# A change to a kernel

A Trainium2 kernel in raw Bass. Each change is traced through the code before it is run; then its result is given, and at the end why.

## The inputs

The reference program's inputs, by name, type and shape:

~~~text
x: float32 [2, 1024, 256]
cond_256: float32 [2, 64]
L0_cond_q_right: float32 [4, 64]
L0_cond_spectral_gate: float32 [1, 1, 1, 64]
L1_cond_Wq: float32 [256, 256]
L1_cond_Wk: float32 [256, 256]
L1_cond_Wv: float32 [256, 256]
L1_cond_Wo: float32 [256, 256]
L1_cond_g1w: float32 [256, 64]
L1_cond_g1b: float32 [256]
L1_cond_b1w: float32 [256, 64]
L1_cond_b1b: float32 [256]
L1_cond_g2w: float32 [256, 64]
L1_cond_g2b: float32 [256]
L1_cond_b2w: float32 [256, 64]
L1_cond_b2b: float32 [256]
L1_cond_gate_w: float32 [1024, 256]
L1_cond_hid_w: float32 [1024, 256]
L1_cond_out_w: float32 [256, 1024]
~~~

## The kernel

This version passes the check below. Parts that the changes do not touch are left out, as marked.

~~~python
import concourse.bass as bass
from concourse import mybir
from contextlib import ExitStack
P = 128
BATCH, SEQ, D = 2, 1024, 256
HEADS, DH = 16, 16
HIDDEN = 1024
QUAT = D // 4
DT = 64
TOK = BATCH * SEQ
NT = TOK // P
CT = 4
CW = CT * P
NCH = NT // CT
BCH = NCH // BATCH
KT = D // P
GH = 4
NG = BATCH * HEADS // GH
LT = SEQ // P
HALF = 512
NHALF = SEQ // HALF
QT = HALF // P
VW = DH + 1
Q_PARTS = (0, 0, 1)
K_PARTS = (0, 1, 0)
PROD_ROWS = DH * len(K_PARTS)
ALL_ROWS = PROD_ROWS + 2
ROWS = 64
PAIRS = GH // 2
SLOTS = 3
EB = 3
PR = 8
LEAD = 10
# ... lines 34 to 39 left out
def build(nc, xt, cond, coef, wt, gwt, ft, out):
# ... lines 41 to 43 left out
    with ctx:
        def sb(name, shape, dt, scope=None):
            return (scope or ctx).enter_context(nc.sbuf_tensor(name, shape, dt))
        def sem(name):
            return ctx.enter_context(nc.semaphore(name))
        ident = sb("ident", [P, P], f32)
        x1 = sb("x1", [P, NT, D], f32)
        attn = sb("attn", [P, NT, D], f32)
        wo_hi, wo_lo = (sb(f"wo_{s}", [P, KT, D], f32r) for s in ("hi", "lo"))
        gb = sb("gb", [P, BATCH, 8], f32)
        sumsq = sb("sumsq", [P, 2, NT], f32)
        ms = sb("ms", [P, 2, NT], f32)
        inv_rms = sb("inv_rms", [P, 2, NT], f32)
        neg_half = sb("neg_half", [P, CT], f32)
        squares = sb("squares", [P, 2, D], bf16)
# ... lines 59 to 66 stand in the diff
        k_st = [sb(f"k_st{i}", [P, PAIRS, SEQ], f32r, scope_b) for i in range(SLOTS)]
        scope_p = ExitStack()
        cond_bc = sb("cond_bc", [P, BATCH, DT], f32, scope_p)
# ... lines 70 to 78 left out
        w_hi = sb("w_hi", [P, 3, KT, D], f32r, scope_p)
        w_lo = sb("w_lo", [P, 3, KT, D], f32r, scope_p)
        x_t = [sb(f"x_t{i}", [P, KT, CW], f32, scope_p) for i in range(2)]
        xs = [sb(f"xs{i}", [P, CT, D], f32, scope_p) for i in range(2)]
# ... lines 83 to 85 left out
        qk_rest = [sb(f"qk_rest{i}", [P, CW], f32, scope_p) for i in range(3)]
        qk_parts = [sb(f"qk_parts{i}", [P, 2, CW], f32r, scope_p) for i in range(4 + DIRECT)]
# ... lines 88 to 93 stand in the diff
        fo_hi = sb("fo_hi", [P, HT, D], f32r, scope_b)
# ... lines 95 to 101 stand in the diff
        scope_b.close()
        yn_hi += [sb(f"yn_hi{i}", [P, KT, CW], f32r) for i in range(BCH, NCH)]
        yn_lo += [sb(f"yn_lo{i}", [P, KT, CW], f32r) for i in range(BCH, NCH)]
        silu_g = [sb(f"silu_g{i}", [P, CW], f32) for i in range(2)]
        h_f = [sb(f"h_f{i}", [P, CW], f32) for i in range(2)]
        h_hi = [sb(f"h_hi{i}", [P, CW], f32r) for i in range(3)]
# ... lines 108 to 113 stand in the diff
        def plan_tile(key, bank):
            before[key] = bank_total[bank]
# ... lines 116 to 119 left out
        NSTEP = NG * NHALF * LT
        UNITS = NG * GH * LT
# ... lines 122 to 127 stand in the diff
        def head_rows(e, n):
            return slice(ROWS * e, ROWS * e + n)
# ... lines 130 to 139 stand in the diff
            first = HU + LEAD + 2 * step
# ... lines 141 to 154 stand in the diff
        e_no = {("S", 0, 0): 0, ("S", 0, 1): 1}
        for step in range(NSTEP):
            for item in ([("S", step, i) for i in (2, 3) if step <= WIDE] + side_items(step)
                         + [("S", step + 1, i) for i in range(2 if step < WIDE else GH) if step + 1 < NSTEP]):
                e_no[item] = len(e_no)
        wide_no = e_no["S", WIDE, 2]
        by_vector = [n for item, n in e_no.items() if n >= wide_no and item[0] != "S"]
        side_no = {}
        for item in [i for step in range(NSTEP) for i in side_items(step)]:
# ... lines 164 to 169 left out
        tail = [("L0", 3), ("SC", 3), ("QK", 0, 2), ("QK", 0, 3), ("xs_T", 2), ("V", 1, 0), ("V", 1, 1),
                ("QK", 1, 2), ("QK", 1, 3), ("xs_T", 3)] + qkv(2) + qkv(3)
        pending = [("pair", u, u + 1) for u in range(0, HU + LEAD, 2)]
        pending.insert((HU + T_AT) // 2, ("T", 0))
        paired = {("L0", 3), ("QK", 0, 2), ("QK", 0, 3), ("V", 1, 0), ("QK", 1, 2), ("xs_T", 3)}
        paired |= {(w, c, j) for c in range(2, NCH) for w, j in (("QK", 1), ("QK", 3), ("V", 1))}
# ... lines 176 to 185 stand in the diff
        qk_no = {tile: i for i, tile in enumerate(qk_tiles)}
        rest_no = {tile: i for i, tile in enumerate(tile for tile in qk_tiles if not direct(*tile))}
# ... lines 188 to 194 left out
        for step in prep:
# ... lines 196 to 203 left out
            elif step == ("item", ("T", 0)):
                plan_ring(("T", 0))
        prep_total = list(bank_total)
        last_use = {}
        for key, (n, _, _) in plan.items():
            if key[0] in ("QK", "V"):
# ... lines 210 to 219 stand in the diff
                n = step[1]
                if n < len(ffn_units):
                    plan_ring(("gate", n))
                    plan_ring(("hid", n))
# ... lines 224 to 230 stand in the diff
        w_loaded = [sem(f"w_loaded{i}") for i in range(2)]
        x_loaded = [sem(f"x_loaded{c}") for c in range(NCH)]
        f_loaded = sem("f_loaded")
        consts_ready = sem("consts_ready")
        tile_filled = sem("tile_filled")
# ... lines 236 to 255 left out
        stack_loaded = [sem(f"stack_loaded{i}") for i in range(SLOTS)]
        max_loaded = [sem(f"max_loaded{i}") for i in range(NHALF * SLOTS)]
# ... lines 258 to 263 left out
        side_filled = sem("side_filled")
        e_used = sem("e_used")
        v_used = sem("v_used")
        pv_done = sem("pv_done")
        o_copied = sem("o_copied")
# ... lines 269 to 275 stand in the diff
        x12_ready = sem("x12_ready")
        ys_ready = sem("ys_ready")
# ... lines 278 to 285 left out
        def wait_filled(eng, *key):
            eng.wait_ge(tile_filled, plan[key][0] + 1)
        def wait_evacuated(eng, *key):
            eng.wait_ge(evacuated[plan[key][1]], plan[key][2])
        def wait_bank(eng, *key):
            if before[key]:
                eng.wait_ge(evacuated[plan[key][1]], before[key])
        def bank_of(*key):
            return psum[:, plan[key][1], :]
        def free_sem(*key):
            return evacuated[plan[key][1]]
# ... lines 297 to 305 left out
        O_BANK = psum[:, 7, :]
# ... lines 307 to 309 left out
        def wait_h_used(eng, n):
            c, ht = ffn_units[n]
            if ht == HT - 1:
                wait_filled(eng, "out", c, CT - 1)
            else:
                eng.wait_ge(h_used, c * (HT - 1) + ht + 1)
# ... lines 316 to 322 stand in the diff
            else:
# ... lines 324 to 337 stand in the diff
        def wait_preparation(eng):
            wait_filled(eng, *last_use[NCH - 1][1])
            eng.wait_ge(parts_ready, len(rest_no))
            for j in range(4):
                wait_saved(eng, j, NCH - 1)
                wait_saved(eng, j, NCH - 2)
        block = ctx.enter_context(nc.Block())
        @block.sync
        def _(sp):
            sp.dma_start(qc[:, :], coef).then_inc(coef_loaded, 16)
            def load_x(c):
                sp.dma_start(x_t[c % 2][:, :, :], xt[c].rearrange("p (k t) -> p k t", k=KT)).then_inc(x_loaded[c], 16)
            load_x(1)
            sp.dma_start(gw[:, :, :], gwt).then_inc(cond_loaded, 16)
            sp.dma_start(cond_bc[:, :, :], cond.partition_broadcast(P)).then_inc(cond_loaded, 16)
            def copy_ones():
                for pair in range(PAIRS):
                    for c in range(BCH):
                        wait_evacuated(sp, "SEL", 1, pair, c)
                for i in range(1, SLOTS):
                    for e in range(2):
                        rows = slice(ROWS * e + PROD_ROWS, ROWS * e + ALL_ROWS)
# ... lines 360 to 370 left out
            def load_stack(g):
                b, hg = g // (NG // BATCH), g % (NG // BATCH)
                if g >= SLOTS:
                    sp.wait_ge(pv_done, (g - SLOTS + 1) * NHALF * LT)
                for j in (hg // 2 * 2, hg // 2 * 2 + 1):
                    for c in range(BCH):
                        wait_saved(sp, j, b * BCH + c)
                ch, tok = slice(hg * GH * DH, (hg + 1) * GH * DH), slice(b * SEQ, (b + 1) * SEQ)
                for w, (stack, parts) in enumerate(((q_st, Q_PARTS), (k_st, K_PARTS))):
                    for i, part in enumerate(parts):
                        src = scr_qk[w, part, ch, tok].rearrange("(p e d) t -> e d p t", e=2, d=DH)
                        for e in range(2):
                            row = ROWS * e + DH * i
                            sp.dma_start(stack[g % SLOTS][row:row + DH, :, :].bitcast(f32), src[e]
                                         ).then_inc(stack_loaded[g % SLOTS], 16)
            def load_max(n):
                slot, half = n // NHALF % SLOTS, n % NHALF
                sp.wait_ge(nmax_split, n + 1)
                sp.dma_start(scr_max[n].rearrange("a r l -> r a l"), nmax_t[:, :, :].bitcast(f32)).then_inc(nmax_saved, 16)
                sp.wait_ge(nmax_saved, 16 * (n + 1))
                src = scr_max[n].rearrange("a (e p t) l -> e a p (t l)", e=2, p=PAIRS)
                for e in range(2):
# ... lines 393 to 398 stand in the diff
                    wait_filled(sp, "L0", rest[0], 1)
                    load_x(rest[0] + 2)
                elif what == "QK":
                    save_parts(*rest)
                    if rest == (1, 1):
                        load_stack(1)
                elif step == ("item", ("pair", 0, 1)):
                    copy_ones()
# ... lines 407 to 418 stand in the diff
                rows = slice((c % BCH) * CW + first * P, (c % BCH) * CW + last * P)
                sp.dma_start(out[c // BCH, rows, :].rearrange("(t p) d -> p t d", p=P),
                             attn[:, c * CT + first:c * CT + last, :]).then_inc(stored, 16)
# ... lines 422 to 425 left out
            sp.wait_ge(stored, 16 * (NCH - 1 + CT))
        @block.gpsimd
        def _(pool):
# ... lines 429 to 438 left out
            nc.gpsimd.memset(v_sb[:, :, :, DH:VW], 1.0).then_inc(consts_ready, 1)
# ... lines 440 to 461 left out
            def split_maxima(n):
                wait_e_used(pool, "T", n)
# ... lines 464 to 467 left out
                nc.gpsimd.tensor_tensor(nmax_t[:, 1, :], nmax_raw[:, :], nmax_t[:, 0, :].bitcast(f32),
                                        ALU.subtract).then_inc(nmax_split, 1)
            for step in prep:
# ... lines 471 to 477 left out
                elif step == ("item", ("T", 0)):
                    split_maxima(0)
                elif step[0] == "QK" and not direct(*step[1:]):
                    c, j = step[1:]
                    n = rest_no[c, j]
                    wait_evacuated(pool, "QK", c, j)
# ... lines 484 to 498 stand in the diff
                    n = fw_steps[step]
                    pool.wait_ge(f_loaded, 16 * (n // 2 + 1))
                    nc.gpsimd.tensor_copy(fw_dst(n, 0), f_raw[:, n % 2, :]).then_inc(fw_hi_ready, 1)
                    pool.wait_ge(fw_hi_ready, n + 1)
# ... lines 503 to 520 stand in the diff
                elif step[0] == "WO" and step[2] == 1:
                    c = step[1]
                    for pair in range(2):
                        wait_evacuated(pool, "WO", c, pair)
                    add_residuals(c)
                elif step[0] == "y_T":
                    low_part2(step[1], step[2])
                elif step[0] == "F" and 1 <= step[1] <= len(ffn_units):
                    n = step[1] - 1
                    pool.wait_ge(h_hi_ready, n + 1)
                    nc.gpsimd.tensor_tensor(h_lo[n % 3][:, :], h_f[n % 2][:, :], h_hi[n % 3][:, :].bitcast(f32),
                                            ALU.subtract).then_inc(h_lo_ready, 1)
        @block.scalar
        def _(act):
# ... lines 535 to 573 left out
            def copy_maxima(n, src):
                if n:
                    act.wait_ge(nmax_split, n)
                return nc.scalar.activation(nmax_raw[:, :], src[0:HU, 0:P], ACT.Copy)
            for step in prep:
                what, rest = step[0], step[1:]
                if what == "W":
                    act.wait_ge(w_loaded[rest[0]], 16)
                    for i in (2 * rest[0], 2 * rest[0] + 1):
                        dst = w_hi[:, i, :, :] if i < 3 else wo_hi[:, :, :]
# ... lines 584 to 586 left out
                elif what == "SEL" and rest[0] == 0:
                    _, pair, c = rest
# ... lines 589 to 591 left out
                elif what == "SC" and rest[0] >= DVE_CHUNKS:
# ... lines 593 to 597 left out
                    for i in range(CT):
                        n = c * CT + i
                        last = nc.scalar.activation(xs[c % 2][:, i, :], x1[:, n, :], ACT.Copy,
# ... lines 601 to 614 left out
                elif what == "V":
# ... lines 616 to 620 left out
                    nc.scalar.activation(v_sb[:, t:t + 2, :, 0:DH],
                                         bank_of("V", c, pair).rearrange("p (t h d) -> p t h d", t=2, d=DH),
                                         ACT.Copy).then_inc(free_sem("V", c, pair), 1)
# ... lines 624 to 634 stand in the diff
                    act.wait_ge(pv_done, LT * (o + 1))
# ... lines 636 to 648 stand in the diff
                for h in range(GH if s < NSTEP else 0):
                    if s and s % LT == 0 and h == PAIRS and s < WIDE:
                        copy_o_bank(s // LT - 1, 0)
                    e, pair = HEAD_ORDER[h]
                    act.wait_ge(scores_filled[e], PAIRS * s + pair + 1)
                    if s >= PR // GH and h == 0:
                        act.wait_ge(pv_done, s - PR // GH + 1)
                    nc.scalar.activation(prob[(GH * s + h) % PR][:, :], e_bank("S", s, h), ACT.Exp
                                         ).then_inc(e_used, 1)
# ... lines 658 to 661 left out
                if s in fw_loads:
# ... lines 663 to 665 left out
                    act.dma_start(f_raw[:, :, :].rearrange("p a n -> p (a n)"), ft[:, r, :]).then_inc(f_loaded, 16)
            def high_hidden(n):
                wait_evacuated(act, "hid", n)
                if n >= 3:
                    wait_h_used(act, n - 3)
# ... lines 671 to 684 stand in the diff
                        sum_squares(1, c * CT + 2 * pair + i, attn[:, c * CT + 2 * pair + i, :])
                elif what == "y_T":
                    norm_affine(1, *rest)
                elif what == "F":
                    n = rest[0]
                    if n < len(ffn_units):
# ... lines 691 to 693 left out
                        nc.scalar.activation(silu_g[n % 2][:, :], bank_of("gate", n), ACT.Silu
                                             ).then_inc(free_sem("gate", n), 1)
# ... lines 696 to 698 left out
        def _(dve):
            steps = [0]
            def link(ins):
                steps[0] += 1
                ins.then_inc(vector_step, 1)
# ... lines 704 to 709 left out
            for pair in range(PAIRS):
                heads = ident[:, 2 * DH * pair:2 * DH * (pair + 1)].rearrange("p (e d) -> p e d", e=2).unsqueeze(2)
                for w, parts in enumerate((Q_PARTS, K_PARTS)):
                    for part in range(2):
                        at = [i for i, x in enumerate(parts) if x == part]
                        dst = sel[:, pair, w, part, :].rearrange("p (e i d) -> p e i d", e=2, d=DH)
# ... lines 716 to 730 left out
            for k, (a, b, op) in enumerate(((1, 2, ALU.add), (3, 2, ALU.subtract), (1, 3, ALU.subtract),
                                            (2, 1, ALU.subtract))):
                last = nc.vector.tensor_tensor(tmp[:, :, k:k + 1], r(a), r(b), op)
# ... lines 734 to 749 left out
            for b in range(BATCH):
# ... lines 751 to 753 left out
                last = nc.vector.tensor_tensor(gb[:, b, :], gb[:, b, :], qc[:, 7:15], ALU.add)
# ... lines 755 to 759 left out
            def scale_tokens(norm, c, src, dst, ready):
                dve.wait_ge(inv_ready, NCH * norm + c + 1)
                for i in range(CT):
                    n = c * CT + i
                    last = nc.vector.tensor_scalar(dst[:, i, :], src[:, n, :], inv_rms[:, norm, n:n + 1], None,
                                                   ALU.mult)
                last.then_inc(ready, 1)
            def copy_tokens(c):
                for pair in range(2):
                    t = c * CT + 2 * pair
                    dve.wait_ge(squares_done, t + 2)
                    nc.vector.tensor_copy(x1[:, t:t + 2, :], bank_of("L0", c, pair).rearrange("p (t d) -> p t d", t=2)
                                          ).then_inc(free_sem("L0", c, pair), 1)
            def item_of_max_slot(item):
# ... lines 774 to 776 left out
                if what == "max":
                    b, (_, e, pair, t) = n // HU % 2, unit(n)
                    t %= QT
                    nc.vector.tensor_reduce(out=nmax[:, b, e, pair, t:t + 1], in_=slot, axis=AX.XY, op=ALU.max,
                                            negate=True).then_inc(max_used, 1)
            def late_item(item):
# ... lines 783 to 800 stand in the diff
                    wait_e_used(dve, *item)
                    for i in range(2):
                        n = NT + t + i
                        dve.wait_ge(squares_done, n - 1)
                        nc.vector.scalar_tensor_tensor(out=squares[:, n % 2, :], in0=attn[:, t + i, :], scalar=1.0,
                                                       in1=attn[:, t + i, :], op0=ALU.mult, op1=ALU.mult,
                                                       accum_out=sumsq[:, 1, t + i:t + i + 1]).then_inc(squares_done, 1)
                    if item[2] == 1:
                        dve.wait_ge(squares_done, NT + CT * (c + 1))
                        mean_squares(1, c)
                        scale_tokens(1, c, attn, xs2, ys_ready)
                else:
# ... lines 813 to 815 left out
                    nc.vector.tensor_scalar(yn_f[:, kt, :], src, gb_col(c // BCH, 1, 0, kt), gb_col(c // BCH, 1, 1, kt),
                                            ALU.mult, ALU.add).then_inc(v_used, 1)
                    wait_e_used(dve, *item)
# ... lines 819 to 831 stand in the diff
                    copy_tokens(rest[0])
                elif what == "SC":
# ... lines 834 to 853 left out
                elif what == "QK" and direct(*rest):
# ... lines 855 to 857 left out
                    nc.vector.scalar_tensor_tensor(out=parts[:, 1, :], in0=bank_of("QK", c, j),
                                                   scalar=1.0 if j % 2 else DH ** -0.5,
                                                   in1=parts[:, 0, :].bitcast(f32), op0=ALU.mult, op1=ALU.subtract
                                                   ).then_inc(free_sem("QK", c, j), 1)
                elif what == "SEL" and rest[0] == 1:
                    _, pair, c = rest
                    wait_filled(dve, *step)
                    nc.vector.tensor_scalar(k_st[0][:, pair, c * CW:(c + 1) * CW], bank_of(*step), ones_col[:, 0:1], None,
                                            ALU.add).then_inc(free_sem(*step), 1)
# ... lines 867 to 869 left out
            if prep_total[7]:
                dve.wait_ge(evacuated[7], prep_total[7])
# ... lines 872 to 882 stand in the diff
                    if s % LT == 0:
                        copy_o_bank_late(s // LT - 1)
                    for item in side_items(s):
                        late_item(item)
# ... lines 887 to 900 stand in the diff
                    t = c * CT + 2 * pair
                    wait_filled(dve, "WO", c, pair)
                    nc.vector.tensor_tensor(attn[:, t:t + 2, :], bank_of("WO", c, pair).rearrange("p (t d) -> p t d", t=2),
                                            x1[:, t:t + 2, :], ALU.add).then_inc(free_sem("WO", c, pair), 1)
                    continue
                if what == "SC":
# ... lines 907 to 911 left out
                if what == "y_T":
                    c, kt = rest
                    wait_evacuated(dve, "y_T", c, kt)
# ... lines 915 to 917 left out
                if n < len(ffn_units):
# ... lines 919 to 922 left out
                    nc.vector.tensor_tensor(h_f[n % 2][:, :], bank_of("hid", n), silu_g[n % 2][:, :], ALU.mult
                                            ).then_inc(free_sem("hid", n), 1)
                if n >= OUT_LAG and ffn_units[n - OUT_LAG][1] == HT - 1:
                    c = ffn_units[n - OUT_LAG][0]
                    dve.wait_ge(x12_ready, c + 1)
                    for tt in range(CT):
                        wait_filled(dve, "out", c, tt)
                        nc.vector.tensor_tensor(attn[:, c * CT + tt, :], bank_of("out", c, tt)[:, 0:D],
                                                x1[:, c * CT + tt, :], ALU.add).then_inc(free_sem("out", c, tt), 1)
        @block.tensor
        def _(pe):
            def blocks(dst, srcs):
                for i, src in enumerate(srcs):
                    last = nc.tensor.transpose(dst[:, i * P:(i + 1) * P], src, ident[:, :])
                return last
# ... lines 938 to 945 stand in the diff
                for i in range(2):
                    t = slice((2 * pair + i) * P, (2 * pair + i + 1) * P)
                    last = split_product(dst[:, i * D:(i + 1) * D],
                                         [(at_hi[:, kt, t], at_lo[:, kt, t]) for kt in range(KT)],
                                         [(wo_hi[:, kt, :], wo_lo[:, kt, :]) for kt in range(KT)])
                return last
            def split_product(dst, stationary, moving, first=True, last=True):
                passes = [(s, m) for (sh, sl), (mh, ml) in zip(stationary, moving)
                          for s, m in ((sl, mh), (sh, ml), (sh, mh))]
                for i, (s, m) in enumerate(passes):
                    ins = nc.tensor.matmul(dst, s, m, start=first and i == 0, stop=last and i == len(passes) - 1)
# ... lines 957 to 966 left out
            def scores_to_max(item, half):
                g, e, pair, lt = unit(item[1])
                rows = head_rows(e, PROD_ROWS)
# ... lines 970 to 980 left out
            def do_pair(*units):
                items = [("max", u) for u in units]
                for item in items:
# ... lines 984 to 992 left out
                    if n < GU and n % (2 * QT) == 0:
                        half, pair = n // HU, n % HU // (2 * QT)
                        for c in range(BCH):
                            wait_evacuated(pe, "SEL", 1, pair, c)
                        wait_evacuated(pe, "SEL", 0, pair, half)
                for half in range(2):
                    for item in items:
                        last = scores_to_max(item, half)
                        if half:
                            last.then_inc(max_filled[unit(item[1])[1]], 1)
            def transpose_maxima(n, dst):
# ... lines 1004 to 1015 stand in the diff
                        pe.wait_ge(e_used, n - EB + 1)
                    return
                if n < wide_no + 4:
                    pe.wait_ge(max_used, len(max_no))
                pe.wait_ge(e_used, scalar_tiles(n - EW + 1))
                behind = sum(v <= n - EW for v in by_vector)
                if behind:
                    pe.wait_ge(v_used, behind)
            def do_side(item):
                what, n = item[0], item[1]
                wait_e_bank(e_no[item])
# ... lines 1027 to 1038 stand in the diff
                    last = blocks(dst, y_blocks(item[2]))
                last.then_inc(side_filled, 1)
            def scores(s, i):
                g, half, kt = s // (NHALF * LT), s // LT % NHALF, s % LT
                n = e_no["S", s, i]
                e, pair = HEAD_ORDER[i]
                rows = head_rows(e, ALL_ROWS)
                wait_e_bank(n)
                if s % LT == 0 and i == 0:
                    pe.wait_ge(max_loaded[NHALF * (g % SLOTS) + half], 16 * 2 * (g // SLOTS + 1))
                nc.tensor.matmul(e_bank("S", s, i), k_st[g % SLOTS][rows, pair, kt * P:(kt + 1) * P],
                                 q_st[g % SLOTS][rows, pair, half * HALF:(half + 1) * HALF],
                                 start=True, stop=True).then_inc(scores_filled[e], 1)
            def values(s, part=None):
                g, kt = s // (NHALF * LT), s % LT
                b, hg = g // (NG // BATCH), g % (NG // BATCH)
# ... lines 1055 to 1063 left out
                for i, (e, pair) in enumerate(HEAD_ORDER):
                    h = 2 * pair + e
                    last = nc.tensor.matmul(O_BANK[32 * h:32 * h + VW, cols], v_sb[:, b * LT + kt, hg * GH + h, :],
# ... lines 1067 to 1072 left out
            for step in prep:
                what, rest = step[0], step[1:]
                if what == "L0":
# ... lines 1076 to 1079 left out
                    for pair in range(2):
                        wait_bank(pe, "L0", c, pair)
                        for i in range(2):
                            t = 2 * pair + i
                            for kt in range(KT):
                                last = nc.tensor.matmul(bank_of("L0", c, pair)[:, i * D:(i + 1) * D],
# ... lines 1086 to 1104 left out
                elif what == "V":
# ... lines 1106 to 1109 left out
                    for i in range(2):
                        t = slice((2 * pair + i) * P, (2 * pair + i + 1) * P)
                        last = split_product(bank_of("V", c, pair)[:, i * D:(i + 1) * D],
# ... lines 1113 to 1126 left out
                    transpose_maxima(0, bank_of("T", 0)).then_inc(tile_filled, 1)
# ... lines 1128 to 1133 left out
            for s in range(NSTEP + 1):
                items = max_items(s) if s < NSTEP else []
# ... lines 1136 to 1163 left out
                if s + 1 < NSTEP:
                    if pair:
                        max_around(items[-1], s + 1, (0, 1))
                    else:
                        for i in (0, 1):
                            scores(s + 1, i)
            pe.wait_ge(e_used, scalar_tiles(len(e_no)))
# ... lines 1171 to 1183 stand in the diff
                if what == "y_T":
                    c, kt = rest
# ... lines 1186 to 1194 stand in the diff
                if n == OUT_LAG:
                    pe.wait_ge(max_used, len(max_no))
                if n < len(ffn_units):
# ... lines 1198 to 1203 stand in the diff
                    for w, name in enumerate(("gate", "hid")):
                        wait_bank(pe, name, n)
                        split_product(bank_of(name, n),
                                      [(fw_hi[:, w, kt, cols], fw_lo[:, w, kt, cols]) for kt in range(KT)],
                                      [(yn_hi[c][:, kt, :], yn_lo[c][:, kt, :]) for kt in range(KT)]
                                      ).then_inc(tile_filled, 1)
                if n >= OUT_LAG:
                    m = n - OUT_LAG
                    c, ht = ffn_units[m]
                    pe.wait_ge(h_lo_ready, m + 1)
                    for tt in range(CT):
# ... lines 1215 to 1217 left out
                        ins = split_product(bank_of("out", c, tt)[:, 0:D], [(h_hi[m % 3][:, t], h_lo[m % 3][:, t])],
                                            [(fo_hi[:, ht, :], fo_lo[:, ht, :])], ht == 0, ht == HT - 1)
                        if ht == HT - 1:
                            ins.then_inc(tile_filled, 1)
                    if ht < HT - 1:
                        ins.then_inc(h_used, 1)
def layouts(x, q_right, gate, wq, wk, wv, wo, norm_w, norm_b, cond, gate_w, hid_w, out_w):
    import numpy as _np
    def turned(w):
        rows, cols = w.shape
# ... lines 1228 to 1245 left out
def kernel(**inputs):
# ... lines 1247 to 1258 left out
    for name, value in laid.items():
        arrays[f"in_{name}"] = _np.ascontiguousarray(value)
        args.append(nc.dram_tensor(f"in_{name}", value.shape, _mybir.dt.from_np(value.dtype), kind="ExternalInput").ap())
    args.append(nc.dram_tensor("out_x", (BATCH, SEQ, D), _mybir.dt.float32, kind="ExternalOutput").ap())
# ... lines 1263 to 1265 left out
~~~

## The check

Each version is built for the chip and then run in the instruction-level simulator with its race detector on. The run must end, and the outputs must be finite and agree with the reference within bounds. A version can fail by a data race, a semaphore race, a deadlock, NaN or inf, wrong values, a read of memory that it has not written, or a refusal by the build. The simulator fills memory that was never written with NaN and refuses most reads of bytes that still belong to an earlier tile.

## Change 1, to the kernel above

~~~diff
--- before.py
+++ after.py
@@ -59,8 +59,6 @@
         nmax = sb("nmax", [P, 2, 2, PAIRS, QT], f32)
         nmax_t = sb("nmax_t", [GH * QT, 2, P], f32r)
         nmax_raw = sb("nmax_raw", [GH * QT, P], f32)
-        o_raw = sb("o_raw", [P, CT, GH, VW], f32)
-        rsum = sb("rsum", [P, CT, GH, 1], f32)
         scope_b = ExitStack()
         v_sb = sb("v_sb", [P, NT, HEADS, VW], f32, scope_b)
         q_st = [sb(f"q_st{i}", [P, PAIRS, SEQ], f32r, scope_b) for i in range(SLOTS)]
@@ -88,6 +86,7 @@
         scope_p.close()
         prob = [sb(f"prob{i}", [P, HALF], f32, scope_b) for i in range(PR)]
         ot = sb("ot", [P, HALF], f32, scope_b)
+        sums = [sb(f"sums{i}", [P, HALF], f32, scope_b) for i in range(NHALF)]
         f_raw = sb("f_raw", [P, 2, 512], f32, scope_b)
         fw_hi = sb("fw_hi", [P, 2, KT, HIDDEN], f32r, scope_b)
         fw_lo = sb("fw_lo", [P, 2, KT, HIDDEN], f32r, scope_b)
@@ -95,7 +94,7 @@
         fo_lo = sb("fo_lo", [P, HT, D], f32r, scope_b)
         at_hi = sb("at_hi", [P, KT, CW], f32r, scope_b)
         at_lo = sb("at_lo", [P, KT, CW], f32r, scope_b)
-        xs2 = sb("xs2", [P, CT, D], f32, scope_b)
+        xs2 = f_raw.rearrange("p a (t d) -> p (a t) d", d=D)
         yn_f = sb("yn_f", [P, KT, CW], f32, scope_b)
         yn_hi = [sb(f"yn_hi{i}", [P, KT, CW], f32r, scope_b) for i in range(BCH)]
         yn_lo = [sb(f"yn_lo{i}", [P, KT, CW], f32r, scope_b) for i in range(BCH)]
@@ -108,6 +107,7 @@
         h_lo = [sb(f"h_lo{i}", [P, CW], f32r) for i in range(3)]
         psum = ctx.enter_context(nc.psum_tensor("psum", [P, 8, 512], f32))
         scr_qk = nc.dram_tensor("scr_qk", (2, 2, D, TOK), f32, kind="Internal").ap()
+        scr_o = nc.dram_tensor("scr_o", (NG * NHALF, P, HALF), f32, kind="Internal").ap()
         scr_max = nc.dram_tensor("scr_max", (NG * NHALF, 2, GH * QT, P), f32, kind="Internal").ap()
         plan, bank_total = {}, [0] * 8
         before = {}
@@ -122,6 +122,7 @@
         GU = GH * LT
         HU = GH * QT
         T_AT = 2
+        DIV_AT = 6
         def unit(u):
             half, pair, t, e = u % GU // HU, u % HU // (2 * QT), u % (2 * QT) // 2, u % 2
             return u // GU, e, pair, half * QT + t
@@ -130,10 +131,9 @@
         HEAD_ORDER = ((0, 0), (0, 1), (1, 0), (1, 1))
         WIDE = (UNITS - HU - LEAD) // 2 + 2
         EW = EB + 4
-        placed = {WIDE: [("a_T", 0, 0), ("a_T", 0, 1)], WIDE + 1: [("WO", 0, 0)], WIDE + 2: [("WO", 0, 1)],
-                  WIDE + 3: [("a_T", 1, 0), ("a_T", 1, 1)], WIDE + 4: [("WO", 1, 0)],
-                  WIDE + 5: [("y_T", 0, 0), ("y_T", 0, 1)], WIDE + 6: [("WO", 1, 1)],
-                  WIDE + 8: [("y_T", 1, 0)], WIDE + 9: [("y_T", 1, 1)]}
+        placed = {WIDE: [("WO", 0, 0)], WIDE + 1: [("WO", 0, 1)], WIDE + 3: [("y_T", 0, 0), ("y_T", 0, 1)],
+                  WIDE + 4: [("WO", 1, 0)], WIDE + 5: [("WO", 1, 1)], WIDE + 8: [("y_T", 1, 0)], WIDE + 9: [("y_T", 1, 1)]}
+        early_cut = NSTEP - 2 * LT
         fw_loads = {8 * r + 4: r for r in range(6)}
         fw_steps = {8 * r + 7 + i: 2 * r + i for r in range(6) for i in range(2)}
         def max_items(step):
@@ -141,14 +141,21 @@
             return [("max", first), ("max", first + 1)] if first < UNITS else []
         def side_items(step):
             items = []
-            if step % LT == 1 and step > LT:
-                items.append(("O", step // LT - 1))
             items += placed.get(step, [])
             first = HU + LEAD + 2 * step
             if first % HU == T_AT and first // HU - 1 < NG * NHALF:
                 items.append(("T", first // HU - 1))
             return items
-        last_output = ("O", NG * NHALF - 1)
+        def output_of(n):
+            g, half = n // NHALF, n % NHALF
+            b, hg = g // (NG // BATCH), g % (NG // BATCH)
+            return b * BCH + half, hg // 2, ROWS * (hg % 2)
+        def raw_outputs(c, kt):
+            return attn[:, c * CT:(c + 1) * CT, :].rearrange("p t d -> p (t d)")[:, kt * HALF:(kt + 1) * HALF]
+        normed_no = {}
+        complete = [n for n in range(NG * NHALF) if output_of(n)[2]]
+        for i, n in enumerate(complete):
+            normed_no[output_of(n)[:2]] = i
         max_no = {}
         for item in [("max", u) for u in range(HU + LEAD)] + [i for step in range(NSTEP) for i in max_items(step)]:
             max_no[item] = len(max_no)
@@ -176,10 +183,10 @@
         prep = early + [("switch",), ("item", pending.pop(0))]
         for what in tail:
             prep.append(what)
+            if pending and pending[0] == ("T", 0):
+                prep.append(("item", pending.pop(0)))
             if what in paired:
                 prep.append(("item", pending.pop(0)))
-                if prep[-1][1][0] == "T":
-                    prep.append(("item", pending.pop(0)))
         def direct(c, j):
             return c < BCH and j < DIRECT
         qk_tiles = [step[1:] for step in prep if step[0] == "QK"]
@@ -210,10 +217,10 @@
                 last_use[key[1]] = max(last_use.get(key[1], (0, ())), (n, key))
         OUT_LAG = 2
         ffn_units = [(c, ht) for c in range(NCH) for ht in range(HT)]
-        fin = ([("F", 0), last_output, ("a_T", 2, 0), ("a_T", 2, 1), ("F", 1), ("WO", 2, 0), ("WO", 2, 1), ("F", 2),
-                ("a_T", 3, 0), ("a_T", 3, 1), ("SC", 2), ("F", 3), ("WO", 3, 0), ("WO", 3, 1), ("F", 4),
-                ("y_T", 2, 0), ("y_T", 2, 1), ("F", 5), ("SC", 3), ("F", 6), ("y_T", 3, 0), ("y_T", 3, 1)]
-               + [("F", n) for n in range(7, len(ffn_units) + OUT_LAG)])
+        fin = ([("CUT", 2), ("F", 0), ("F", 1), ("WO", 2, 0), ("WO", 2, 1), ("DIV", NG * NHALF - 1), ("F", 2), ("SC", 2),
+                ("CUT", 3), ("F", 3), ("F", 4), ("y_T", 2, 0), ("y_T", 2, 1), ("F", 5), ("WO", 3, 0), ("WO", 3, 1), ("F", 6),
+                ("SC", 3), ("F", 7), ("F", 8), ("y_T", 3, 0), ("y_T", 3, 1)]
+               + [("F", n) for n in range(9, len(ffn_units) + OUT_LAG)])
         ring[0] = 0
         for step in fin:
             if step[0] == "F":
@@ -224,7 +231,7 @@
                 if n >= OUT_LAG and ffn_units[n - OUT_LAG][1] == HT - 1:
                     for tt in range(CT):
                         plan_tile(("out", ffn_units[n - OUT_LAG][0], tt), tt)
-            elif step[0] != "SC":
+            elif step[0] in ("WO", "y_T"):
                 plan_ring(step)
         coef_loaded = sem("coef_loaded")
         cond_loaded = sem("cond_loaded")
@@ -269,7 +276,10 @@
         o_half_done = sem("o_half_done")
         nmax_hi_ready = sem("nmax_hi_ready")
         nmax_split = sem("nmax_split")
-        rsum_ready = sem("rsum_ready")
+        o_saved = sem("o_saved")
+        o_loaded = [sem(f"o_loaded{i}") for i in range(NHALF)]
+        at_lo_ready = sem("at_lo_ready")
+        o_inverted = sem("o_inverted")
         o_normed = sem("o_normed")
         at_hi_ready = sem("at_hi_ready")
         squares_done = sem("squares_done")
@@ -316,7 +326,7 @@
         def wait_item(eng, *item):
             eng.wait_ge(max_used, max_no[item] + 1)
         def wait_e_used(eng, *item):
-            if item in (("T", 0), last_output):
+            if item == ("T", 0):
                 wait_evacuated(eng, *item)
             elif e_no[item] in by_vector:
                 eng.wait_ge(v_used, by_vector.index(e_no[item]) + 1)
@@ -324,14 +334,14 @@
                 eng.wait_ge(e_used, scalar_tiles(e_no[item] + 1))
         def scalar_tiles(n):
             return n - sum(v < n for v in by_vector)
-        def last_o_of(c):
-            return NHALF * (NG // BATCH * (c // BCH + 1) - 1) + c % BCH
         def fw_dst(n, part):
             r, i = n // 2, n % 2
             if r < 4:
                 return (fw_hi, fw_lo)[part][:, r // 2, r % 2, i * 512:i * 512 + 512]
             ht = 4 * (r - 4) + 2 * i
             return (fo_hi, fo_lo)[part][:, ht:ht + 2, :].rearrange("p a d -> p (a d)")
+        def wait_filled_side(eng, *item):
+            eng.wait_ge(side_filled, side_no[item] + 1)
         def wait_saved(eng, j, c):
             count = c // 2 + 1 if j < DIRECT else c + 1
             eng.wait_ge(parts_saved[part_buffer(c, j)], 16 * count)
@@ -393,6 +403,22 @@
                     sp.dma_start(q_st[slot][ROWS * e + PROD_ROWS:ROWS * e + ALL_ROWS, :, half * HALF:(half + 1) * HALF
                                             ].bitcast(f32), src[e]
                                  ).then_inc(max_loaded[NHALF * slot + half], 16)
+            def turn_outputs(n):
+                c, kt, row = output_of(n)
+                sp.wait_ge(o_copied, 2 * (n + 1))
+                sp.dma_start(scr_o[n], ot[:, :]).then_inc(o_saved, 16)
+                sp.wait_ge(o_saved, 16 * (n + 1))
+                if n == 0:
+                    wait_preparation(sp)
+                used = [i for i, m in enumerate(complete) if m < n and m % NHALF == n % NHALF]
+                if used:
+                    sp.wait_ge(o_normed, used[-1] + 1)
+                for h in range(GH):
+                    rows = slice(row + DH * h, row + DH * (h + 1))
+                    sp.dma_start(raw_outputs(c, kt)[rows, :], scr_o[n, 32 * h:32 * h + DH, :]
+                                 ).then_inc(o_loaded[n % NHALF], 16)
+                    sp.dma_start(sums[n % NHALF][rows, :], scr_o[n, 32 * h + DH, :].partition_broadcast(DH)
+                                 ).then_inc(o_loaded[n % NHALF], 16)
             for step in prep:
                 what, rest = step[0], step[1:]
                 if what == "L0" and rest[0] + 2 < NCH:
@@ -407,12 +433,12 @@
                 elif step == ("item", ("T", 0)):
                     load_max(0)
             load_stack(2)
-            for g in range(1, NG):
-                if SLOTS <= g + 1 < NG:
-                    load_stack(g + 1)
-                load_max(NHALF * g - 1)
-                load_max(NHALF * g)
-            load_max(NHALF * NG - 1)
+            for n in range(1, NG * NHALF):
+                load_max(n)
+                if n % NHALF and SLOTS <= n // NHALF + 2 < NG:
+                    load_stack(n // NHALF + 2)
+                turn_outputs(n - 1)
+            turn_outputs(NG * NHALF - 1)
             def store(c, first, last):
                 for tt in range(first, last):
                     wait_evacuated(sp, "out", c, tt)
@@ -484,15 +510,22 @@
                     parts = qk_parts[part_buffer(c, j)]
                     nc.gpsimd.tensor_tensor(parts[:, 1, :], qk_rest[n % 3][:, :], parts[:, 0, :].bitcast(f32),
                                             ALU.subtract).then_inc(parts_ready, 1)
+            def split_outputs(c):
+                for kt in range(KT):
+                    pool.wait_ge(o_normed, normed_no[c, kt] + 1)
+                    if 0 < c <= BCH:
+                        wait_filled_side(pool, "WO", c - 1, 1)
+                    elif c > BCH:
+                        wait_filled(pool, "WO", c - 1, 1)
+                    nc.gpsimd.tensor_copy(at_hi[:, kt, :], raw_outputs(c, kt)).then_inc(at_hi_ready, 1)
+                    pool.wait_ge(at_hi_ready, KT * c + kt + 1)
+                    nc.gpsimd.tensor_tensor(at_lo[:, kt, :], raw_outputs(c, kt), at_hi[:, kt, :].bitcast(f32),
+                                            ALU.subtract).then_inc(at_lo_ready, 1)
             def normalise(n):
-                pool.wait_ge(rsum_ready, n + 1)
-                g, half = n // NHALF, n % NHALF
-                b, hg = g // (NG // BATCH), g % (NG // BATCH)
-                t = b * LT + half * CT
-                nc.gpsimd.tensor_tensor(
-                    attn[:, t:t + CT, hg * GH * DH:(hg + 1) * GH * DH].rearrange("p t (h d) -> p t h d", d=DH),
-                    o_raw[:, :, :, 0:DH], rsum[:, :, :, :].to_broadcast([P, CT, GH, DH]), ALU.mult
-                ).then_inc(o_normed, 1)
+                c, kt, _ = output_of(n)
+                pool.wait_ge(o_inverted, normed_no[c, kt] + 1)
+                nc.gpsimd.tensor_tensor(raw_outputs(c, kt), raw_outputs(c, kt), sums[n % NHALF][:, :], ALU.mult
+                                        ).then_inc(o_normed, 1)
             wait_preparation(pool)
             for step in range(NSTEP):
                 if step in fw_steps:
@@ -503,18 +536,24 @@
                     nc.gpsimd.tensor_tensor(fw_dst(n, 1), f_raw[:, n % 2, :], fw_dst(n, 0).bitcast(f32), ALU.subtract
                                             ).then_inc(fw_ready, 1)
                 for item in side_items(step):
-                    if item[0] == "O":
-                        normalise(item[1])
-                    elif item[0] == "T":
+                    if item[0] == "T":
                         split_maxima(item[1])
                     elif item[0] == "WO" and item[2] == 1:
                         wait_e_used(pool, *item)
                         inverse_root(1, item[1])
                         add_residuals(item[1])
+                        if item[1] == 0:
+                            split_outputs(1)
                     elif item[0] == "y_T":
                         low_part2(item[1], item[2])
+                if step % LT == DIV_AT and step // LT - 1 in complete:
+                    normalise(step // LT - 1)
+                if step == early_cut:
+                    split_outputs(0)
             for step in fin:
-                if step == last_output:
+                if step[0] == "CUT":
+                    split_outputs(step[1])
+                elif step[0] == "DIV":
                     normalise(step[1])
                 elif step[0] == "SC":
                     inverse_root(1, step[1])
@@ -624,11 +663,6 @@
                 elif step == ("item", ("T", 0)):
                     wait_filled(act, "T", 0)
                     copy_maxima(0, bank_of("T", 0)).then_inc(free_sem("T", 0), 1)
-            def copy_outputs(n, src):
-                if n:
-                    act.wait_ge(o_normed, n)
-                o = src.rearrange("p (t h d) -> p t h d", t=CT, h=GH)
-                return nc.scalar.activation(o_raw[:, :, :, :], o[:, :, :, 0:VW], ACT.Copy)
             def copy_o_bank(o, part):
                 cols = slice(part * (HALF // 2), (part + 1) * (HALF // 2))
                 if part:
@@ -636,13 +670,12 @@
                 else:
                     act.wait_ge(o_half_done, o + 1)
                     if o:
-                        act.wait_ge(side_filled, side_no["O", o - 1] + 1)
+                        act.wait_ge(o_saved, 16 * o)
                 nc.scalar.activation(ot[:, cols], O_BANK[:, cols], ACT.Copy).then_inc(o_copied, 1)
             def side_item(item):
                 act.wait_ge(side_filled, side_no[item] + 1)
                 src = e_bank(*item)
-                ins = copy_maxima(item[1], src) if item[0] == "T" else copy_outputs(item[1], src)
-                ins.then_inc(e_used, 1)
+                copy_maxima(item[1], src).then_inc(e_used, 1)
             wait_filled(act, *last_use[NCH - 1][1])
             act.wait_ge(w_lo_ready, 4)
             for s in range(NSTEP + 1):
@@ -671,14 +704,7 @@
                 nc.scalar.activation(h_hi[n % 3][:, :], h_f[n % 2][:, :], ACT.Copy).then_inc(h_hi_ready, 1)
             for step in fin:
                 what, rest = step[0], step[1:]
-                if what == "O":
-                    wait_filled(act, *step)
-                    copy_outputs(rest[0], bank_of(*step)).then_inc(free_sem(*step), 1)
-                elif what == "a_T":
-                    c, kt = rest
-                    wait_filled(act, "a_T", c, kt)
-                    nc.scalar.activation(at_hi[:, kt, :], bank_of("a_T", c, kt), ACT.Copy).then_inc(at_hi_ready, 1)
-                elif what == "WO":
+                if what == "WO":
                     c, pair = rest
                     wait_evacuated(act, "WO", c, pair)
                     for i in range(2):
@@ -783,18 +809,7 @@
                 what, c = item[0], item[1]
                 dve.wait_ge(side_filled, side_no[item] + 1)
                 src = e_bank(*item)
-                if what == "O":
-                    dve.wait_ge(o_normed, c)
-                    o = src.rearrange("p (t h d) -> p t h d", t=CT, h=GH)
-                    nc.vector.tensor_copy(o_raw[:, :, :, :], o[:, :, :, 0:VW]).then_inc(v_used, 1)
-                    reciprocal_sums(c)
-                elif what == "a_T":
-                    kt = item[2]
-                    nc.vector.tensor_copy(at_hi[:, kt, :], src).then_inc(at_hi_ready, 1)
-                    dve.wait_ge(at_hi_ready, KT * c + kt + 1)
-                    nc.vector.tensor_tensor(at_lo[:, kt, :], src, at_hi[:, kt, :].bitcast(f32), ALU.subtract
-                                            ).then_inc(v_used, 1)
-                elif what == "WO":
+                if what == "WO":
                     t = c * CT + 2 * item[2]
                     nc.vector.tensor_tensor(attn[:, t:t + 2, :], src.rearrange("p (t d) -> p t d", t=2),
                                             x1[:, t:t + 2, :], ALU.add).then_inc(v_used, 1)
@@ -819,13 +834,11 @@
                     nc.vector.tensor_copy(yn_hi[c][:, kt, :], yn_f[:, kt, :]).then_inc(yn_hi_ready, 1)
             def copy_o_bank_late(o):
                 dve.wait_ge(pv_done, LT * (o + 1))
-                dve.wait_ge(side_filled, side_no["O", o - 1] + 1)
+                dve.wait_ge(o_saved, 16 * o)
                 nc.vector.tensor_copy(ot[:, :], O_BANK).then_inc(o_copied, 2)
-            def reciprocal_sums(n):
-                wait_e_used(dve, "O", n)
-                if n:
-                    dve.wait_ge(o_normed, n)
-                nc.vector.reciprocal(rsum[:, :, :, :], o_raw[:, :, :, DH:VW]).then_inc(rsum_ready, 1)
+            def invert_sums(n):
+                dve.wait_ge(o_loaded[n % NHALF], 16 * 2 * GH * (n // NHALF + 1))
+                nc.vector.reciprocal(sums[n % NHALF][:, :], sums[n % NHALF][:, :]).then_inc(o_inverted, 1)
             for step in prep:
                 what, rest = step[0], step[1:]
                 if what == "L0" and rest[0] < NCH - 1:
@@ -872,11 +885,11 @@
             nc.vector.memset(O_BANK, 0.0).then_inc(o_cleared, 1)
             for s in range(NSTEP):
                 for i, item in enumerate(max_items(s)):
-                    if i == 1 and s % LT == 2 and s > LT:
-                        reciprocal_sums(s // LT - 1)
+                    if i == 1 and s % LT == DIV_AT and s // LT - 1 in complete:
+                        invert_sums(s // LT - 1)
                     item_of_max_slot(item)
-                if s % LT == 2 and s > LT and len(max_items(s)) < 2 and s < WIDE:
-                    reciprocal_sums(s // LT - 1)
+                if s % LT == DIV_AT and s // LT - 1 in complete and len(max_items(s)) < 2:
+                    invert_sums(s // LT - 1)
                 if s == WIDE:
                     wait_preparation(dve)
                 if s >= WIDE:
@@ -887,14 +900,10 @@
             copy_o_bank_late(NSTEP // LT - 1)
             for step in fin:
                 what, rest = step[0], step[1:]
-                if what == "O":
-                    reciprocal_sums(rest[0])
+                if what == "DIV":
+                    invert_sums(rest[0])
                     continue
-                if what == "a_T":
-                    c, kt = rest
-                    dve.wait_ge(at_hi_ready, KT * c + kt + 1)
-                    nc.vector.tensor_tensor(at_lo[:, kt, :], bank_of("a_T", c, kt), at_hi[:, kt, :].bitcast(f32),
-                                            ALU.subtract).then_inc(free_sem("a_T", c, kt), 1)
+                if what == "CUT":
                     continue
                 if what == "WO":
                     c, pair = rest
@@ -938,8 +947,6 @@
             def transposes(key, srcs):
                 wait_bank(pe, *key)
                 blocks(bank_of(*key), srcs).then_inc(tile_filled, 1)
-            def a_blocks(c, kt):
-                return [attn[:, c * CT + t, kt * P:(kt + 1) * P] for t in range(CT)]
             def y_blocks(kt):
                 return [xs2[:, t, kt * P:(kt + 1) * P] for t in range(CT)]
             def project_out(dst, pair):
@@ -1004,12 +1011,6 @@
                 wait_item(pe, "max", HU * n + HU - 1)
                 return nc.tensor.transpose(dst[0:HU, 0:P], nmax[:, n % 2, :, :, :].rearrange("p e a t -> p (e a t)"),
                                            ident[:, :])
-            def transpose_outputs(n, dst):
-                pe.wait_ge(o_copied, 2 * (n + 1))
-                return blocks(dst, [ot[:, t * P:(t + 1) * P] for t in range(CT)])
-            def attn_blocks(c, kt):
-                pe.wait_ge(o_normed, last_o_of(c) + 1)
-                return a_blocks(c, kt)
             def wait_e_bank(n):
                 if n < wide_no:
                     if n >= EB:
@@ -1027,12 +1028,8 @@
                 dst = e_bank(*item)
                 if what == "T":
                     last = transpose_maxima(n, dst)
-                elif what == "O":
-                    last = transpose_outputs(n, dst)
-                elif what == "a_T":
-                    last = blocks(dst, attn_blocks(n, item[2]))
                 elif what == "WO":
-                    wait_e_used(pe, "a_T", n, 1)
+                    pe.wait_ge(at_lo_ready, KT * (n + 1))
                     last = project_out(dst, item[2])
                 else:
                     pe.wait_ge(ys_ready, n + 1)
@@ -1171,13 +1168,9 @@
             pe.wait_ge(v_used, len(by_vector))
             for step in fin:
                 what, rest = step[0], step[1:]
-                if what == "a_T":
-                    transposes(("a_T", *rest), attn_blocks(*rest))
-                    continue
                 if what == "WO":
                     c, pair = rest
-                    for kt in range(KT):
-                        wait_evacuated(pe, "a_T", c, kt)
+                    pe.wait_ge(at_lo_ready, KT * (c + 1))
                     wait_bank(pe, "WO", c, pair)
                     project_out(bank_of("WO", c, pair), pair).then_inc(tile_filled, 1)
                     continue
@@ -1186,9 +1179,6 @@
                     pe.wait_ge(ys_ready, c + 1)
                     transposes(("y_T", c, kt), y_blocks(kt))
                     continue
-                if what == "O":
-                    wait_bank(pe, *step)
-                    transpose_outputs(rest[0], bank_of(*step)).then_inc(tile_filled, 1)
                 if what != "F":
                     continue
                 n = rest[0]
@@ -1198,6 +1188,8 @@
                     c, ht = ffn_units[n]
                     if n == 0:
                         pe.wait_ge(fw_ready, len(fw_steps))
+                    if n == 1:
+                        pe.wait_ge(o_copied, 2 * NG * NHALF)
                     if ht == 0:
                         pe.wait_ge(yn_lo_ready, KT * (c + 1))
                     cols = slice(ht * P, (ht + 1) * P)
~~~

### Trace

**Step 1. Hunks in order.**
- `o_raw` and `rsum` go; `sums[0..1]` ([P, 512] f32) come after `ot`. `xs2` becomes a view of `f_raw`. DRAM `scr_o` is new.
- `DIV_AT = 6`; `placed` loses the `a_T` items; `early_cut`, `output_of`, `raw_outputs`, `complete` and `normed_no` appear; the `O` items go.
- `prep` takes ("T", 0) on its own; `fin` is reordered with CUT and DIV.
- Semaphores: `rsum_ready` out; `o_saved`, `o_loaded[2]`, `at_lo_ready`, `o_inverted` in.
- SP: `turn_outputs`, new loop order. Pool: `split_outputs`, in-place `normalise`. ACT: output copies gone, `ot` guarded by `o_saved`. DVE: `invert_sums`. PE: no output transposes, waits on `at_lo_ready` and `o_copied`.

**Step 2. Numbers.** NG = 8, NHALF = 2, LT = 8, NSTEP = 128, UNITS = 256, WIDE = (256-16-10)//2+2 = 117, `early_cut` = 112. `complete` = 2, 3, 6, 7, 10, 11, 14, 15. `normed_no`: (0,0)=0, (1,0)=1, (0,1)=2, (1,1)=3, (2,0)=4, (3,0)=5, (2,1)=6, (3,1)=7.

**Step 3. Is the layout right?** O_BANK holds head h at partitions 32h..32h+16, the sum at 32h+16. The loads take 16 rows to `row + 16h`, and the sum row broadcast to the same 16 rows of `sums`. Channel hg*64+16h+d equals kt*128 + row + 16h + d with kt = hg//2 and row = 64*(hg%2). Columns are the 512 tokens of chunk b*2+half, so `at_hi[:, kt, t]` is [channels, tokens], as `project_out` needs for a stationary operand. Values hold.

**Step 4. Is every byte of `ot` and `sums` written before use?** `memset(O_BANK, 0.0)` covers the gap rows, so the full save of `ot` is defined. n=0 fills rows 0-63 of `sums[0]`, n=2 rows 64-127. `invert_sums(2)` waits 16*2*4*(1+1) = 256, exactly both sets of eight DMAs. The total is the full one, so the Trainium skill's DMA page warning about partial counts on a shared semaphore does not bite, provided no later load can add. n=4 waits `o_normed` >= 1, which follows `invert_sums(2)`, so none can. Middle: n=8 waits 3, meaning n=6 is normalised. Last: n=15 has used = indices 1, 3, 5, so it waits 6, meaning n=11.

**Step 5. Does `ot` get overwritten during its save?** ACT waits `o_saved` >= 16*o in part 0; DVE waits the same in `copy_o_bank_late`. SP saves o-1 after `o_copied` >= 2o. For o=14, DVE needs 224, which follows `o_copied` >= 28, so ACT's +1s and DVE's +2 cannot mix. The DRAM reads follow `o_saved` >= 16(n+1).

**Step 6. Can SP deadlock?** T(n) sits at step 8n-4, so load_max(n) comes before turn(n-1), which needs step 8n. load_stack(3) comes at n=3, waiting `pv_done` 16; T(3) is at step 20. Stack g is first used by unit 32g, at step 16g-13; it is issued near 16g-28. turn(4) at about step 40 needs normalise(2) at step 30. DVE's invert(m) at 8(m+1)+6 needs turn(m), whose inputs are T(m+1) at 8m+4 and the output copy near 8(m+1). Every edge points backwards.

**Step 7. Do the DIV sites match?** s%8 == 6 gives n=2 at 30, 3 at 38, then 62, 70, 94, 102, each with two max items, so the `i == 1` branch fires once. n=14 is at s=126, where `max_items` is empty (26+2s >= 256 from 115), so the second branch fires. n=15 is the DIV in `fin`. Pool uses the same order, and `o_inverted` counts 1..8.

**Step 8. `attn` as scratch.** WO(c, pair) writes exactly the bytes of `raw_outputs(c, pair)`. Could it overwrite bytes not yet split? PE first waits `at_lo_ready` >= 2(c+1), both kt halves, and DVE waits the filled tile. For in-place multiply then copy on Pool, the GPSIMD page of the Trainium skill says consecutive Pool instructions are no barrier; `split_outputs` waits `o_normed` and then `at_hi_ready`. At reuse, chunks 1 and 2 wait side item WO(c-1, 1) and chunk 3 waits `wait_filled` of WO(2, 1): PE has finished reading `at_*`.

**Step 9. `xs2` over `f_raw`.** The last load is at step 44, the last Pool read at step 48. The first `scale_tokens(1, 0)` is at step 118 and waits `inv_ready`, which Pool raises after those reads. Size: 2*512 = 4*256. Chunk 1 is scaled after DVE handled y_T(0, *), and SC 3 after y_T(2, 1).

**Step 10. Memory under `sums`.** It lies over the closed `scope_p`, at bytes 18432-22528; `f_raw` shifts to 22528-26624. SP calls `wait_preparation` before its first load. For `f_raw`, ACT's wait lines are left out; visible `scope_p` sizes put `qk_rest` at 29184 or higher, so only PE-read or DMA-loaded buffers lie under it, and ACT waited the last QK/V tile. Tensors made after `scope_b.close()` take 36864 bytes, inside `v_sb` and `q_st` (41984), so `ot`, `sums` and `f_raw` are untouched. Space falls by 1152 bytes.

**Step 11. `prep`.** `pending` has 13 pairs and T; one pair goes first, leaving 12 pairs for 12 paired items. T now comes alone after the ninth pair (units to 17), before the next pair. Units 0-15 are issued, and nothing is left in the list.

**Step 12. `fin`.** CUT 2 needs `o_normed` 7, reached at s=126. WO(2) needs `at_lo_ready` 6. DIV 15 needs turn(15), which needs DVE's last copy before `fin`. CUT 3 follows DIV on Pool; WO(3) needs 8. PE's h_lo waits match Pool's F order. O_BANK was formerly protected by the output transpose after F 0; now `if n == 1: pe.wait_ge(o_copied, 32)` stands in the same place, before the third ring tile. F 0 keeps its first two ring positions.

**Step 13. E banks.** Fourteen O items vanish before WIDE, so `wide_no` shifts by 14 and changes modulo 3. The mapping in `e_bank` is left out, so its rotation cannot be checked; the printed waits all derive from `wide_no`.

**Step 14. Legality.** Pool touches only SBUF operands: `attn`, `sums`, `at_*`. Its f32r copies and subtracts have the form already used for `fw_dst`. DMAs are f32 to f32 with 2 KiB rows and matching shapes.

**Step 15. Weighing.** No fault was found on the printed lines. The riskiest new access is the load into `sums` and `attn` by `turn_outputs`; it is closed by `wait_preparation(sp)`, the `o_normed` wait and the exact `o_loaded` count. The remaining doubt is the unseen `e_bank` mapping and ring. The forecast is a pass.

Verdict before the run: it passes the check (chance of passing: 83 in 100).

### Result

The version passed the check.

## Why change 1 passed

A near version failed with a data race:

~~~text
PsumBankConflict: PSUM bank conflict (core 0): PE WRITE(psum) and the earlier DVE READ(psum) both use PSUM bank 7, partitions 0-31, and nothing orders them: the earlier instruction is DVE instruction #367 and engine PE is only synchronized with DVE instructions through #365.
Prior Instruction I-3291 : DVE TensorCopy out=[dt.float32@ot_set:[[512, 128], [1, 512]]] in=[dt.float32@psum_set+3584:[[4096, 128], [1, 512]]]  update:S[o_copied]+=2
[cut]
~~~

From that version to this one:

~~~diff
--- before.py
+++ after.py
@@ -1189,4 +1189,6 @@
                     if n == 0:
                         pe.wait_ge(fw_ready, len(fw_steps))
+                    if n == 1:
+                        pe.wait_ge(o_copied, 2 * NG * NHALF)
                     if ht == 0:
                         pe.wait_ge(yn_lo_ready, KT * (c + 1))
~~~

The place most easily broken is PSUM bank 7. There `copy_o_bank_late(NSTEP // LT - 1)` still reads `O_BANK` through `nc.vector.tensor_copy(ot[:, :], O_BANK)` while PE enters `fin`.

Earlier, `transpose_outputs`, run after `("F", 0)`, made PE wait on `o_copied` before its later ring tiles. The change removes that transpose and its wait. `if n == 1: pe.wait_ge(o_copied, 2 * NG * NHALF)` puts an equal wait in the same position. The value is 2·8·2 = 32, the full count over 16 outputs. DVE's last copy adds the final 2, so PE passes only once that read is complete.

The near version lacks only this line. Its message names the `TensorCopy` from `psum_set+3584` (word 7·512, bank 7) that updates `o_copied` by 2. PE is synchronized with DVE only through #365, and the copy is #367. The PE write is not named. It is likely a tile of `F` 1 or soon after, since the ring's bank order is left out.

The rule comes from the message, and the Trainium skill's PSUM page agrees: two engines on one bank and quadrant must be ordered.

On a chip. No chip run of this version is shown, and a pass in the simulator leaves that open.

The trace in hindsight. The forecast was right. Step 12 decided it: it names the lost protection of `O_BANK`, the replacement wait at `n == 1` and the value 32. Step 15 ranks the `turn_outputs` loads as riskiest, whereas the near run failed at the bank of step 12. 

Recounted and agreeing: 256 for `invert_sums(2)`, 224 and 28 for o=14, 12 paired items, 36864 and 41984 bytes, 14 removed `O` items before WIDE.

Step 10 rests partly on left-out `scope_p` and ACT lines, step 12 on the left-out ring order, step 13 on the left-out `e_bank`. The pass settles these for the checker only.

To carry over. When a change deletes a PE instruction that carried a wait on another engine's PSUM read, check that something still orders PE's next write to that bank and quadrant after that read.
